# A change to a kernel

A Trainium2 kernel in raw Bass. Each change is traced through the code before it is run; then its result is given, and at the end why.

## The inputs

From the reference program:

~~~python
kernel_name = 'mk_gnn_preln_d4_gnn_r32_2cb539'
~~~

The reference program's inputs, by name, type and shape:

~~~text
x: float32 [3125, 128]
src: int32 [50000]
dst: int32 [50000]
edge_weight: float32 [50000]
L0_gnn_weight: float32 [128, 128]
L0_gnn_bias: float32 [128]
L1_gnn_Wl: float32 [128, 128]
L1_gnn_bl: float32 [128]
L1_gnn_Wr: float32 [128, 128]
L1_gnn_br: float32 [128]
L2_gnn_gat_W0: float32 [8, 128, 16]
L2_gnn_gat_a0_src: float32 [8, 16]
L2_gnn_gat_a0_dst: float32 [8, 16]
L2_gnn_gat_W1: float32 [8, 128, 128]
L2_gnn_gat_a1_src: float32 [8, 128]
L2_gnn_gat_a1_dst: float32 [8, 128]
L2_gnn_gcn_W0: float32 [128, 128]
L2_gnn_gcn_W1: float32 [128, 128]
L3_gnn_t: float32 [10, 128]
L3_gnn_init_weight: float32 [1, 128, 128]
L3_gnn_root_weight: float32 [1, 1, 128, 128]
L3_gnn_bias: float32 [1, 1, 1, 128]
~~~

## The kernel

This version passes the check below. Parts that the changes do not touch are left out, as marked.

~~~python
from contextlib import ExitStack
import concourse.bass as bass
from concourse import mybir
F32, BF16 = mybir.dt.float32, mybir.dt.bfloat16
F32R = mybir.dt.float32r
I32, U32, I16 = mybir.dt.int32, mybir.dt.uint32, mybir.dt.int16
ALU = mybir.AluOpType
ACT = mybir.ActivationFunctionType
AX_X = mybir.AxisListType.X
AX_XY = mybir.AxisListType.XY
P = 128
D = 128
N = 3125
NB = -(-N // P)
NP = NB * P
E = 50000
NC = 392
WIN = 16
H = 8
BC = 8
NBATCH = NC // BC
BIG = 1e30
STEPS = 10
GUARD = 5000
WORDS = 53200
CW = NB * NP // 2
# ... lines 27 to 32 left out
        self.sem, self.n = sem, 0
# ... lines 34 to 41 left out
        self.sem, self.base = sem, base
    def at(self, n):
        return self.base + n
class Signal:
    def __init__(self, sem):
        self.sem, self.end = sem, 0
# ... lines 48 to 56 left out
        self.c0 = c0
# ... lines 58 to 74 left out
    def __init__(self, at, word, end=WORDS):
        self.at, self.word, self.end = at, word, end
# ... lines 77 to 88 left out
def build(nc, a, out):
    ctx = ExitStack()
    with ctx:
        sem = lambda name: ctx.enter_context(nc.semaphore(name))
# ... lines 93 to 96 left out
        def at(word, shape, dt=F32, parts=P):
            n = 1
            for s in shape:
                n *= s
            w = n if dt in (F32, I32, U32) else -(-n // 2)
            assert word + w <= WORDS, (word, w)
            v = arena[0:parts, word:word + w]
            if dt != F32:
                v = v.bitcast(dt)
            if len(shape) == 2:
                v = v.rearrange("p (a b) -> p a b", b=shape[1])
            if len(shape) == 3:
                v = v.rearrange("p (a b c) -> p a b c", b=shape[1], c=shape[2])
            return v
# ... lines 111 to 128 left out
        ident = wide[:, P:2 * P]
# ... lines 130 to 232 left out
        def setup():
# ... lines 234 to 243 left out
            ends, ends_i, behind = s0.get([NB - 1]), s0.get([NB - 1], I32), s0.get([NB - 1])
# ... lines 245 to 406 left out
        l1_product, l1_evicted, l1_agg, l1_degrees = (sem(f"l1_{v}") for v in ("product", "evicted", "agg", "degrees"))
# ... lines 408 to 416 left out
        low_at = keep_end + NP
# ... lines 418 to 441 left out
        NODES = [Node(b) for b in range(NB)]
        FIRST_LATE = next(b for b in range(NB) if NODES[b].slot + 32 > NC)
        QUARTERS = [(b, q) for b in range(FIRST_LATE) for q in range(NLOW // QUAD)]
        def layer0_edges(early):
# ... lines 446 to 474 left out
            LAST = max(NC + 3, max(n.slot for n in NODES) + 17)
# ... lines 476 to 509 left out
            def dve(e):
# ... lines 511 to 528 left out
                def marks(g):
                    c0 = g * BC
# ... lines 531 to 534 left out
                def weigh(g):
                    c0 = g * BC
# ... lines 537 to 568 left out
                def high(n):
                    e.wait_ge(l1_h_made, n.b + 1)
                    ready[n.b] = do(e.tensor_copy(part_of(n.b, 0), Hh[n.k]))
# ... lines 572 to 579 left out
                def low(n):
                    e.wait_ge(own, ready[n.b])
                    e.tensor_tensor(part_of(n.b, 2), R1, part_of(n.b, 1), ALU.subtract).then_inc(l1_split, 1)
# ... lines 583 to 664 left out
            def act(e):
# ... lines 666 to 670 left out
                for c in range(LAST + 1):
# ... lines 672 to 679 left out
                    if 3 <= c < NC + 3:
# ... lines 681 to 689 left out
                        e.activation(first.of(ACC0, j), windows_in(j)[:, 0, 0:WIN], ACT.Copy).then_inc(l0_acc, 1)
# ... lines 691 to 694 left out
                    if c in take_at:
# ... lines 696 to 700 left out
                        e.activation(CT[i % 2], banks[:, 7, :].bitcast(BF16)[:, 0:QUAD * P], ACT.Copy, scale=LARGE, accum_out=indeg_in[:, q, b:b + 1]).then_inc(l1_evicted, 1)
# ... lines 702 to 765 left out
        def layer1_sums(begin, early):
            early.weights = node_weights.use(early.landed)
            AHEAD = 6
# ... lines 769 to 779 left out
            turned_in = lambda t: banks[:, (3, 7)[t % 2], :].bitcast(BF16)
# ... lines 781 to 800 left out
            def pe(e):
                def turn(t):
                    s0, b, q = late[t]
                    if t < 2:
                        e.wait_ge(l1_evicted, base)
                        e.wait_ge(early.added.sem, early.added.at(NB))
                    else:
                        e.wait_ge(l1_evicted, base + t - 1)
                    for s in range(q if s0 == ONE else QUAD):
                        block = C[:, ONE, (b + s) * P:(b + s + 1) * P] if s0 == ONE else C[:, s0 + q * QUAD + s, b * P:(b + 1) * P]
                        x = e.transpose(turned_in(t)[:, s * P:(s + 1) * P], block, identb)
                    x.then_inc(l1_turned, 1)
# ... lines 813 to 835 left out
            def act(e):
                begin(e)
                for t, (s0, b, q) in enumerate(late):
# ... lines 839 to 849 left out
                    if t == first_done:
                        for k in range(NLOW // QUAD):
                            e.wait_ge(l1_product, base + first_done - 2 + k)
                            e.activation(at(agg_at + k * QUAD * P, [QUAD * P]), banks[:, 4 + k, :], ACT.Copy).then_inc(l1_agg, 1)
                    if t == single_done:
                        e.wait_ge(l1_product, base + single_done)
                        e.activation(agg_of(ONE), banks[:, 4, 0:P], ACT.Copy).then_inc(l1_agg, 1)
                for k in range(NLOW // QUAD):
                    e.wait_ge(l1_product, base + len(late) - 2 + k)
                    e.activation(at(keep_end + k * QUAD * P, [QUAD * P]), banks[:, k, :], ACT.Copy).then_inc(l1_agg, 1)
# ... lines 860 to 880 left out
        def layer1_nodes(begin):
# ... lines 882 to 930 left out
            def act(e):
                begin(e)
                for g, (b0, n) in enumerate(groups()):
# ... lines 934 to 937 left out
                    e.activation(Ht[k][:, 0:n * P], banks[:, 6 + k, 0:n * P], ACT.Copy).then_inc(copied.sem, 1)
# ... lines 939 to 983 left out
        def layer1_tables(begin, early):
# ... lines 985 to 1067 left out
            def act(e):
                def copy_rows(g):
# ... lines 1070 to 1073 left out
                    e.activation(Ht[g % 2][:, 0:n * P], banks[:, 6, 0:n * P], ACT.Copy).then_inc(copied.sem, 1)
# ... lines 1075 to 1088 left out
                def tables(g):
# ... lines 1090 to 1093 left out
                    e.activation(H2t[g % 2][:, 0:n * P], banks[:, 7, 0:n * P], ACT.Copy).then_inc(n1_copied, 1)
                    for b in range(b0, b0 + n):
                        e.wait_ge(n1_table, b + 1)
                        e.activation(T0[:, b, :], banks[:, 4 + b % 2, 0:ROW], ACT.Copy).then_inc(n1_rows, 1)
# ... lines 1098 to 1191 left out
        def scores(i, turn, Hn, V, ES, space, begin):
# ... lines 1193 to 1198 left out
            def sp(e):
                begin(e)
                e.dma_start(Wg, gat[i]["W"].rearrange("h f k -> f h k")).then_inc(sc_w, 16)
                for j, k in enumerate(("src", "dst")):
                    if j:
                        e.wait_ge(sc_scaled, 2 * turn + 1)
                    e.dma_start(av.rearrange("p h k -> p (h k)"), gat[i][k].rearrange("h k -> (h k)").partition_broadcast(P)).then_inc(sc_a, 16)
            def pe(e):
                begin(e)
                e.wait_ge(sc_vec, turn + 1)
# ... lines 1209 to 1221 left out
            def act(e):
                for g, (b0, n) in enumerate(groups()):
# ... lines 1224 to 1227 left out
                    e.activation(Ht[k][:, 0:n * P], banks[:, 6 + k, 0:n * P], ACT.Copy).then_inc(copied.sem, 1)
            def dve(e):
                begin(e)
                e.wait_ge(sc_w, 16 * (turn + 1))
                for j in range(2):
                    e.wait_ge(sc_a, 32 * turn + 16 * (j + 1))
                    dve_own.settle(e)
                    e.tensor_tensor(pr, Wg, av, ALU.mult).then_inc(sc_scaled, 1)
                    e.wait_ge(sc_scaled, 2 * turn + j + 1)
# ... lines 1237 to 1246 left out
        def layer2_tables0(begin):
            H2 = at(keep_end, [NB, D])
            space = Space(at, keep_end + NP)
            V, ES = space.get([2 * H]), space.get([NB, 2 * H])
# ... lines 1251 to 1271 left out
        def layer2_edges(i, begin, nodes):
# ... lines 1273 to 1313 left out
            before = lambda ring, k: len(range(k, NBATCH, ring)) if i else 0
# ... lines 1315 to 1354 left out
            def dve(e):
# ... lines 1356 to 1359 left out
                def one_hot(b):
                    c0 = b * BC
                    if b >= RO:
                        e.wait_ge(e2_mm, nc0 + c0 + BC - RO * BC)
                    e.tensor_copy(OH[b % RO][:, :, WIN], SHARED[:, c0:c0 + BC])
                    e.tensor_tensor(OH[b % RO][:, :, 0:WIN], iota_w.unsqueeze(1).broadcast_to([P, BC, WIN]),
                                    REL[:, c0:c0 + BC].unsqueeze(2).broadcast_to([P, BC, WIN]), ALU.is_equal).then_inc(e2_onehot, 1)
                    e.wait_ge(e2_dst[b % 2], 16 * (before(2, b % 2) + b // 2 + 1))
# ... lines 1368 to 1412 left out
                def maxima(b):
                    k4, k3, k2 = b % R4, b % R3, b % 2
                    o = banks[0:64, 3, 0:2]
                    c0 = b * BC
                    if b >= R3:
                        e.wait_ge(e2_mm, nc0 + c0 + BC - R3 * BC)
# ... lines 1419 to 1493 left out
            def pe(e):
# ... lines 1495 to 1503 left out
                def turn(b):
                    e.wait_ge(e2_windows, nb0 + b + 1)
                    if b:
                        e.wait_ge(e2_ot, nb0 + b)
                        e.wait_ge(e2_sum, nb0 + b)
                    e.transpose(banks[:, 0, :].bitcast(BF16)[:, 0:P], OHW[b % 2], identb).then_inc(e2_turned, 1)
# ... lines 1510 to 1515 left out
                def turn_logits(b):
# ... lines 1517 to 1519 left out
                    e.transpose(banks[0:64, 2, 0:P], Z[b % 2], ident).then_inc(e2_zt, 1)
# ... lines 1521 to 1535 left out
                def turn_back(b):
# ... lines 1537 to 1539 left out
                    e.transpose(banks[:, 3, P:P + 64], DF[b % 2], ident[0:64, 0:64]).then_inc(e2_back, 1)
# ... lines 1541 to 1580 left out
            def act(e):
# ... lines 1582 to 1586 left out
                def windows_alone(b):
# ... lines 1588 to 1590 left out
                    e.activation(OHW[b % 2].rearrange("p (c w) -> p c w", w=WIN), OH[b % RO][:, :, 0:WIN], ACT.Copy).then_inc(e2_windows, 1)
                def turned(b):
# ... lines 1593 to 1595 left out
                    e.activation(OT[b % 2], banks[:, 0, :].bitcast(BF16)[:, 0:P], ACT.Copy).then_inc(e2_ot, 1)
                def logits_turned(b):
# ... lines 1598 to 1600 left out
                    e.activation(ZT[b % R3], banks[0:64, 2, 0:P], ACT.Copy).then_inc(e2_ztc, 1)
# ... lines 1602 to 1604 left out
                def turned_back(b):
# ... lines 1606 to 1608 left out
                    e.activation(A[b % R3][:, :, 0:H], banks[:, 3, P:P + 64].rearrange("p (c h) -> p c h", h=H), ACT.Copy).then_inc(e2_a, 1)
                def high_part(b):
# ... lines 1611 to 1615 left out
                    e.activation(AP[k3][:, :, 0, :], A[k3], ACT.Copy).then_inc(e2_hi, 1)
                def keep_shared(g):
# ... lines 1618 to 1622 left out
                    e.activation(SHW[g % 2], weights_in(c)[:, WIN:WIN + 1], ACT.Copy).then_inc(e2_kept, 1)
                def store(c):
# ... lines 1625 to 1632 left out
                    e.activation(first.of(acc, c), sums_in(c)[:, :, 0:WIN], ACT.Copy).then_inc(e2_acc, 1)
                    if c:
                        e.wait_ge(e2_sacc, nc0 + c)
                    e.activation(first.of(SACC, c), weights_in(c)[:, 0:WIN], ACT.Copy).then_inc(e2_sacc, 1)
# ... lines 1637 to 1680 left out
        def layer2_nodes0(begin, rows, turn=0):
            K = D // H
            space = Space(at, node_at)
            SV = space.get([NB, H + 1])
            Wg, Wc = space.get([H, K]), space.get([D])
            EX = space.get([NB, D])
            V = at(node_at, [2 * H])
            ES = at(node_at + 2 * H, [NB, 2 * H])
# ... lines 1689 to 1754 left out
        def layer2_mid(begin):
# ... lines 1756 to 1758 left out
            V, ES, SV = space.get([2 * H]), space.get([NB, 2 * H]), space.get([NB, H + 1])
# ... lines 1760 to 1784 left out
            def pe(e):
# ... lines 1786 to 1798 left out
                def turn(g):
                    b0, n = spans[g]
                    e.wait_ge(made.sem, made.at(g + 1))
                    if g >= 2:
                        e.wait_ge(copied.sem, copied.at(g - 1))
                    for q in range(n):
                        x = e.transpose(banks[:, 6 + g % 2, q * P:(q + 1) * P], X1[:, b0 + q, :], ident)
                    x.then_inc(turned.sem, 1)
# ... lines 1807 to 1824 left out
            def act(e):
# ... lines 1826 to 1836 left out
                def copy(g):
# ... lines 1838 to 1842 left out
                    e.activation(HT[k][:, 0:n * P], banks[:, 6 + k, 0:n * P], ACT.Copy).then_inc(copied.sem, 1)
# ... lines 1844 to 1849 left out
            def dve(e):
# ... lines 1851 to 1855 left out
                e.tensor_reduce(V, PR.rearrange("p a (h k) -> p (a h) k", k=D), AX_X, ALU.add).then_inc(sc_vec, 1)
# ... lines 1857 to 1862 left out
                def scale(g):
# ... lines 1864 to 1894 left out
        def layer2_nodes1(begin, rows):
            space = Space(at, node_at)
            SV = space.get([NB, H + 1])
# ... lines 1898 to 1950 left out
                layer_norm_dve(e, ln, X1, X2, Space(at, ln_at)).then_inc(made.sem, 1)
            return Stage(sp=sp, act=act, dve=dve, pe=pe, done=done)
        t_loaded, t_less, t_exp, t_norm, t_spread, t_made = (sem(f"t_{k}") for k in ("loaded", "less", "exp", "norm", "spread", "made"))
        d_scales = sem("d_scales")
        d_rows_in = [sem(f"d_rows_in{k}") for k in range(2)]
        d_rows_kept, d_diagonal, d_tx, d_mm, d_turned, d_summed = (sem(f"d_{k}") for k in ("rows_kept", "diagonal", "tx", "mm", "turned", "summed"))
        d_hi, d_split, d_even_act, d_even_dve = (sem(f"d_{k}") for k in ("hi", "split", "even_act", "even_dve"))
        HALFW = 448
        RANGES = [(0, 2 * HALFW), (2 * HALFW, 2 * HALFW), (4 * HALFW, 2 * HALFW), (6 * HALFW, HALFW)]
        TILES = 8
        tiles_at = -(-(tables_at + 32) // P) * P - 32
        turned_at = tiles_at + TILES * HALFW
        U_at = turned_at + 2 * 2 * HALFW
        UW = (NB - 1) * 2 * D + D
        scales_at = U_at + UW
        tb_at = tables_at + 2 * NB * 3 * D // 2 + 2 * NB + 10 * D
        tn_at = tb_at + STEPS * D
        TB = at(tb_at, [STEPS, D])
        tn, tm = at(tn_at, [STEPS]), at(tn_at + STEPS, [2])
        end_weights_at = tb_at - 100
        space3 = Space(at, end_weights_at, tb_at + (STEPS - 1) * D)
        end_Wg, end_Wc = space3.get([H, D]), space3.get([D])
        sdeg, dinv, dinvl, dinv2l = (space3.get([NB]) for _ in range(4))
# ... lines 1974 to 1977 left out
        T_even = rounded("counts_even", tiles_at, TILES * HALFW)
        U_parts = rounded("u_parts", U_at, UW)
        def weights_t(begin, bank, room, rows=tuple(range(STEPS))):
# ... lines 1981 to 1992 left out
            def dve(e):
# ... lines 1994 to 2006 left out
                e.tensor_copy(TB[:, rows[0]:, :].rearrange("p k f -> p (k f)"),
                              banks[:, bank:bank + 3, :].rearrange("p a f -> p (a f)")[:, 0:len(rows) * D]).then_inc(t_made, 1)
            return Stage(sp=sp, act=act, dve=dve, pe=pe)
        LAST, HALF = NB - 1, P // 2
# ... lines 2011 to 2015 left out
        def u_part(sb, j, rows=HALF):
            p, w = part_at(sb, j)
            return U_parts[p if sb < LAST else slice(p.start, p.start + rows), w:w + D]
        def u_high(sb, rows=HALF):
            return u_part(sb, 0, rows)
        def rows_of(v, sb, rows=HALF):
            return v if sb < LAST else v[0:rows]
# ... lines 2023 to 2025 left out
        class EndNodes:
            EARLY = NB - 2
# ... lines 2028 to 2063 left out
            def scaled_in(self, h, n, b):
                if b < self.EARLY:
                    return self.sums(h, n, b)
                low = 2 * D + (b - self.EARLY) * D
                return at(U_at, [H + 1, 4 * D])[:, h:h + n, low:low + D]
            def places(self, b, part):
                bank = {NB - 2: (2, 0, 3), NB - 1: (4, 5, 6)}.get(b, (2, 2, 2))[part]
# ... lines 2071 to 2098 left out
            def keep_weights(self, e, b):
                weight_sums, three = self.places(b, 0)
                e.wait_ge(self.product.sem, self.product.at(3 * b + 1))
                e.activation(self.SV[b % 2], weight_sums, ACT.Copy).then_inc(self.raw.sem, 1)
# ... lines 2103 to 2110 left out
            def weigh(self, e, b):
                SV = self.SV[b % 2]
# ... lines 2113 to 2116 left out
            def summed(self, e, b, step):
                do, settle = dve_own.do, lambda: dve_own.settle(e)
                g = self.span_of(b)
                x = self.XB[:, b - self.SPANS[g][0], :]
                heads = lambda h, n: self.scaled_in(h, n, b)
                one = lambda h: heads(h, 1)[:, 0, :]
                if step == 0:
                    self.evicted(e, b, 3)
                settle()
                if step < 2:
                    n = (4, 2)[step]
                    do(e.tensor_tensor(heads(0, n), heads(0, n), heads(n, n), ALU.add))
                if step == 2:
                    do(e.tensor_tensor(one(0), one(0), one(1), ALU.add))
                    settle()
                    do(e.tensor_tensor(one(0), one(0), one(H), ALU.max))
                if step == 3:
                    e.wait_ge(self.x_in.sem, self.x_in.at(16 * (g + 1)))
                    e.tensor_tensor(x, x, one(0), ALU.add).then_inc(self.added.sem, 1)
                    e.wait_ge(self.added.sem, self.added.at(b + 1))
                    do(e.bn_stats(self.stats[b % 2], x))
                if step == 4:
                    do(e.bn_aggr(self.mv[:, b, :], self.stats[b % 2]))
# ... lines 2140 to 2176 left out
            def begin_act(self, e):
                e.wait_ge(self.var.sem, self.var.at(1))
                e.activation(sdeg, dinv2l, ACT.Sqrt).then_inc(self.std.sem, 1)
            def begin_dve(self, e):
                e.tensor_scalar_add(dinv2l, indeg, 1.0).then_inc(self.var.sem, 1)
# ... lines 2182 to 2184 left out
            def degrees(self, e):
# ... lines 2186 to 2191 left out
                e.tensor_scalar_mul(dinv2l, dinv2l, LARGE).then_inc(d_scales, 1)
# ... lines 2193 to 2236 left out
        def layer2_end(ends):
            LATE = (NB - 2, NB - 1)
            G_LATE = ends.NS - 1
            def done(e):
                e.wait_ge(ends.stored.sem, ends.stored.at(16 * ends.NS))
            def sp(e):
                words = lambda b0, b1: slice(b0 * NP // 2, b1 * NP // 2)
                halves = lambda v: v[:, words(0, 18)].rearrange("p (h s w) -> p h s w", s=2, w=NP // 2)
                def returned(j, h0, h1, s):
                    e.dma_start(halves(counts)[:, h0:h1, s, :], halves(adj_rows)[:, h0:h1, s, :]).then_inc(ends.back[j].sem, 16)
                e.wait_ge(ends.made.sem, ends.made.at(G_LATE))
                returned(0, 0, 7, 0)
                e.wait_ge(e2_mm, 2 * NC)
                e.dma_start(counts[:, words(18, 24)], adj_rows[:, words(18, 24)]).then_inc(ends.back[1].sem, 16)
                e.wait_ge(ends.product.sem, ends.product.at(3 * NB))
                e.wait_ge(ends.added.sem, ends.added.at(LATE[0]))
# ... lines 2253 to 2255 left out
                for p in (0, HALF):
                    e.dma_start(counts[p:p + HALF, words(24, 25)], adj_rows[0:HALF, words(24, 25)]).then_inc(ends.back[3].sem, 16)
            def pe(e):
# ... lines 2259 to 2263 left out
                for b in LATE:
                    for k in range(3):
                        ends.products(e, b, k)
                ends.evicted(e, NB - 1, 3)
            def act(e):
                for b in LATE:
                    ends.keep_weights(e, b)
                    for k in range(3):
                        ends.scaled(e, b, k)
            def dve(e):
                for k in range(2, 5):
                    ends.summed(e, LATE[0] - 1, k)
                for b in LATE:
# ... lines 2277 to 2283 stand in the diff
            for s in range(STEPS - 1):
                order = SOURCES if s == 0 else tuple(range(NB))
                if s:
                    plan += [(s, sb, (r,)) for r in range(4) for sb in order[:LAG]]
                plan += [(s, sb, (0, 1, 2, 3)) for sb in order[LAG if s else 0:END]]
                plan += [(s, sb, (r,)) for r in range(4) for sb in order[END:]]
            return plan
        def diffusion(begin, ends):
            VISITS = visits()
            PIECE = [(s, sb, r) for s, sb, ranges in VISITS for r in ranges]
            FULL = 4 * NB
            FIRST = [sum(len(v[2]) for v in VISITS[:i]) for i in range(len(VISITS))]
            COUNT = len(PIECE)
# ... lines 2297 to 2317 stand in the diff
            h_turned, h_copied = node_turned.use(len(PAIRS)), node_copied.use(len(PAIRS))
            product, scaled, made, stored = node_product.use(NGS), node_added.use(NGS), node_made.use(NGS), node_stored[1].use(16 * NGS + 16)
            space = Space(at, turned_at, U_at)
            TX = [space.get([D]) for _ in range(3)]
# ... lines 2322 to 2327 stand in the diff
            space = Space(at, tn_at + STEPS + 2)
            Wi, Bi = space.get([D]), space.get([D])
            DEAD = FULL * last + 4 * -(-NB // 2)
            def turned_sum(r):
                return W[r % 2]
            def tile(n):
                return T_even[:, n % TILES * HALFW:(n % TILES + 1) * HALFW]
            def piece_done(e, n):
                e.wait_ge(d_mm, n + 1)
            def even_columns(sb, r):
                d0, w = RANGES[r]
# ... lines 2339 to 2341 left out
            def even_counts(e, n):
                s, sb, r = PIECE[n]
                if n >= TILES:
                    piece_done(e, n - TILES)
                if s == 0:
                    ends.wait(e, sb)
                into = tile(n)[:, 0:RANGES[3][1]] if r == 3 else tile(n)
# ... lines 2349 to 2356 stand in the diff
                for j, (b, n) in enumerate(PAIRS):
                    if j:
                        e.wait_ge(d_rows_kept, 16 * j)
                    e.wait_ge(h_copied.sem, h_copied.at(j + 1))
                    e.dma_start(turned_rows[:, b * P:(b + n) * P], HS[j % 3][:, 0:n * P]).then_inc(d_rows_kept, 16)
                e.wait_ge(d_tx, NB)
                late = lambda v: v[:, words(14, 18)].rearrange("p (h s w) -> p h s w", s=2, w=NP // 2)[:, :, 0, :]
                e.dma_start(late(counts), late(adj_rows)).then_inc(ends.back[4].sem, 16)
                e.wait_ge(d_rows_kept, 16 * len(PAIRS))
                e.wait_ge(d_split, NB)
                for s in range(STEPS - 1):
                    for r, (d0, w) in enumerate(RANGES):
                        if s == last and r >= 2:
                            e.wait_ge(product.sem, product.at(2 * (r - 1)))
                        elif r >= 2:
                            e.wait_ge(d_turned, turns_made(s, r - 2))
                        elif s:
                            e.wait_ge(d_turned, turns_made(s - 1, r + 2))
                        e.dma_start(turned_sum(r)[:, 0:w], turned_rows[:, d0:d0 + w]).then_inc(d_rows_in[r % 2], 16)
# ... lines 2376 to 2383 left out
            def pool(e):
                def scaled_rows(n):
                    sb = SOURCES[n]
                    e.wait_ge(ends.made.sem, ends.made.at(ends.span_of(sb) + 1))
                    if n >= 3:
                        e.wait_ge(d_split, n - 2)
                    e.tensor_tensor(TX[n % 3], ends.home(sb), TB[:, STEPS - 1, :], ALU.mult).then_inc(d_tx, 1)
                def diagonal(b):
                    if b >= 4:
                        e.wait_ge(h_turned.sem, h_turned.at((b - 4) // 2 + 1))
                    e.tensor_scalar(DG[b % 4], ident, sdeg[:, b:b + 1], None, ALU.mult).then_inc(d_diagonal, 1)
                e.wait_ge(t_made, 1)
                e.wait_ge(d_scales, 2)
                e.wait_ge(ends.product.sem, ends.product.at(3 * NB - 2))
                for n in range(9):
                    scaled_rows(n)
                for b0, n in PAIRS:
# ... lines 2401 to 2404 left out
            def pe(e):
                def matmuls(v):
                    s, sb, ranges = VISITS[v]
                    order = order_of(s)
                    e.wait_ge(d_hi, NB * s + order.index(sb) + 1)
                    e.wait_ge(d_split, NB * s + order.index(sb) + 1)
                    if s == 0:
                        ends.wait(e, sb)
                    parts = 1 if sb == LAST else 2
                    for j in range(parts):
                        weight = U_parts[:, sb * 2 * D + j * D:sb * 2 * D + (j + 1) * D]
                        start, stop = sb == order[0] and j == 0, sb == order[-1] and j == parts - 1
                        for i, r in enumerate(ranges):
                            n = FIRST[v] + i
# ... lines 2419 to 2426 stand in the diff
                            if j == 0:
                                e.wait_ge(d_even_act if by_act(n) else d_even_dve, evens[n])
                            if r < 3:
                                x = e.matmul(banks[:, 2 * r + 1, 0:HALFW], weight, tile(n), start=start, stop=stop)
                            else:
                                x = e.matmul(banks[:, 6, 0:w], weight, tile(n)[:, 0:w], start=start, stop=stop)
                            if j == parts - 1:
                                x.then_inc(d_mm, 1)
                def turn_h(j):
                    b0, n = PAIRS[j]
                    e.wait_ge(d_diagonal, b0 + n)
                    if j:
                        e.wait_ge(h_copied.sem, h_copied.at(j))
# ... lines 2440 to 2458 stand in the diff
                    e.wait_ge(o_weight, 1)
                    for q in range(n):
                        b = b0 + q
                        c0 = b * P - RANGES[r][0]
                        rows = P if b < LAST else N - LAST * P
                        x = e.matmul(banks[0:rows, bank, q * D:(q + 1) * D], turned_sum(r)[:, c0:c0 + rows], Wi, start=True, stop=True)
                    x.then_inc(product.sem, 1)
                for v, (s, sb, ranges) in enumerate(VISITS):
                    matmuls(v)
# ... lines 2468 to 2475 stand in the diff
            def act(e):
                def high_first(n):
                    sb = SOURCES[n]
                    if sb == 1:
# ... lines 2480 to 2492 stand in the diff
                    if j >= 3:
                        e.wait_ge(d_rows_kept, 16 * (j - 2))
                    e.activation(HS[j % 3][:, 0:n * P], banks[:, 7, 0:n * P], ACT.Copy).then_inc(h_copied.sem, 1)
                def scaled_product(g):
                    r, b0, n, bank = GROUPS[g]
# ... lines 2498 to 2500 left out
                    for q in range(n):
                        b = b0 + q
                        rows = P if b < LAST else N - LAST * P
                        x = e.activation(XO[g % 2][0:rows, q, :], banks[0:rows, bank, q * D:(q + 1) * D], ACT.Copy, scale=dinv[0:rows, b:b + 1])
                    x.then_inc(scaled.sem, 1)
                def store(g):
                    r, b0, n, bank = GROUPS[g]
# ... lines 2508 to 2510 left out
                    else:
                        e.dma_start(blocks(out[b0 * P:LAST * P, :]), XR[:, b0:LAST, :]).then_inc(stored.sem, 16)
                        e.dma_start(out[LAST * P:N, :], XR[0:N - LAST * P, LAST, :]).then_inc(stored.sem, 16)
                for n in range(-8, COUNT):
                    m = n + AHEAD
                    if 0 <= m < COUNT and paired[m] and PIECE[m][2] == 0:
                        s, sb, r = PIECE[m]
                        if m + 1 >= TILES:
                            piece_done(e, m + 1 - TILES)
                        if s == 0:
                            ends.wait(e, sb)
                        k = m % TILES * HALFW
                        both = C_even[:, sb, 0:4 * HALFW].rearrange("p (i two) -> p i two", two=2)[:, :, 0]
                        e.activation(T_even[:, k:k + 2 * HALFW], both, ACT.Copy).then_inc(d_even_act, 2)
                    elif 0 <= m < COUNT and by_act(m) and not paired[m]:
                        into, counts = even_counts(e, m)
                        e.activation(into, counts, ACT.Copy).then_inc(d_even_act, 1)
                    ends.late_act(e, n)
                    if n % 2 == 0 and (n + 8) // 2 < NB:
# ... lines 2530 to 2537 stand in the diff
                            store(group_at[n] - 2)
                scaled_product(NGS - 1)
                for g in range(NGS - 3, NGS):
                    store(g)
            def dve(e):
                do, settle = dve_own.do, lambda: dve_own.settle(e)
                def low_first(n):
                    sb = SOURCES[n]
# ... lines 2546 to 2559 stand in the diff
                    d0, w = RANGES[r]
                    rows = turned_sum(r)
                    piece_done(e, FULL * s + range_end[r] - 1)
                    e.wait_ge(d_rows_in[r % 2], 16 * (2 * s + r // 2 + 1))
                    if r == 3:
                        e.scalar_tensor_tensor(rows[:, 0:w], rows[:, 0:w], tn[:, k:k + 1], banks[:, 6, 0:w], ALU.mult, ALU.add).then_inc(d_summed, 1)
                    else:
                        two = rows.rearrange("p (i two) -> p i two", two=2)
                        e.scalar_tensor_tensor(two[:, :, 1], two[:, :, 1], tn[:, k:k + 1], banks[:, 2 * r, 0:HALFW], ALU.mult, ALU.add)
                        e.scalar_tensor_tensor(two[:, :, 0], two[:, :, 0], tn[:, k:k + 1], banks[:, 2 * r + 1, 0:HALFW], ALU.mult, ALU.add).then_inc(d_summed, 1)
                def rows_out(g):
                    r, b0, n, bank = GROUPS[g]
# ... lines 2572 to 2575 left out
                    do(e.tensor_tensor(xo[:, 0:whole, :], xo[:, 0:whole, :], Bi.unsqueeze(1).broadcast_to([P, whole, D]), ALU.add))
                    if whole < n:
                        do(e.tensor_tensor(xo[0:N - LAST * P, whole, :], xo[0:N - LAST * P, whole, :], Bi[0:N - LAST * P], ALU.add))
                    settle()
                    if whole < n:
                        do(e.scalar_tensor_tensor(xr[0:N - LAST * P, whole, :], xo[0:N - LAST * P, whole, :], 0.0, xr[0:N - LAST * P, whole, :], ALU.max, ALU.add))
# ... lines 2582 to 2587 stand in the diff
                        ends.evicted(e, NB - 1, 3)
                        do(e.memset(U_parts[:, LAST * 2 * D:LAST * 2 * D + D].bitcast(F32), 0.0))
                        settle()
                    if 0 <= n + AHEAD < COUNT and not by_act(n + AHEAD):
                        into, counts = even_counts(e, n + AHEAD)
# ... lines 2593 to 2602 stand in the diff
                    if n in group_at and group_at[n]:
                        rows_out(group_at[n] - 1)
                rows_out(NGS - 2)
                rows_out(NGS - 1)
            return Stage(sp=sp, act=act, pool=pool, dve=dve, pe=pe)
        def output(begin):
            space = Space(at, tables_at + NB * 3 * D)
# ... lines 2610 to 2616 left out
            def sp(e):
# ... lines 2618 to 2621 left out
                for g, (b0, n) in enumerate(groups()):
# ... lines 2623 to 2644 left out
            def act(e):
                begin(e)
                for g, (b0, n) in enumerate(groups()):
# ... lines 2648 to 2651 left out
                    e.activation(YT[k][:, 0:n * P], banks[:, k, 0:n * P], ACT.Copy).then_inc(copied.sem, 1)
# ... lines 2653 to 2675 left out
        low = Space(at, ring_at + 2 * NP, CW)
# ... lines 2677 to 2693 left out
        def my(e, turn, value=16):
            e.wait_ge(turn, value)
            e.sem_clear(turn)
# ... lines 2697 to 2738 left out
        def pass_pe(e, kind, i):
            table, cols, key, other = pass_of(kind, i)
            with e.Fori(0, NC):
                my(e, turn_pe)
                e.matmul(banks[:, 0, 0:P], KF.broadcast_to([P, P]), ident, start=True, stop=True).then_inc(turn_dve, 16)
                if kind == MAXIMA:
                    for h in range(cols):
                        my(e, turn_pe)
                        e.matmul(banks[:, 1, 0:P], VA[:, h:h + 1].broadcast_to([P, P]), ident, start=True, stop=True).then_inc(turn_dve, 16)
# ... lines 2748 to 2834 left out
        def any_sums(layer, begin):
# ... lines 2836 to 2853 left out
            def pe(e):
                pass_pe(e, kind, 0)
                for b in range(NB):
                    my(e, turn_pe)
                    e.transpose(banks[:, 0, 0:P], LB0[:, 0:D], ident).then_inc(turn_dve, 16)
# ... lines 2859 to 2879 left out
        def any_attention(i, begin):
# ... lines 2881 to 2893 left out
            def pe(e):
                pass_pe(e, MAXIMA, i)
                pass_pe(e, ATTENTION, i)
                for b in range(NB):
                    for h in range(H + 1):
                        my(e, turn_pe)
                        e.transpose(banks[:, 0, 0:P], LB2[:, h * D:(h + 1) * D], ident).then_inc(turn_dve, 16)
                    my(e, turn_pe)
                    e.transpose(banks[0:H + 1, 0, 0:P], LB2[:, (H + 1) * D:COLS], ident).then_inc(turn_dve, 16)
# ... lines 2903 to 2918 left out
        def any_diffusion(begin):
# ... lines 2920 to 2940 left out
            def dve(e):
# ... lines 2942 to 2951 left out
                e.tensor_tensor(Y, HX, weight(STEPS - 1), ALU.mult).then_inc(turn_dve, 16)
# ... lines 2953 to 2988 left out
        def regular_stages():
# ... lines 2990 to 2994 left out
            ends = EndNodes()
# ... lines 2996 to 3090 left out
~~~

## The check

Each version is built for the chip and then run in the instruction-level simulator with its race detector on. The run must end, and the outputs must be finite and agree with the reference within bounds. A version can fail by a data race, a semaphore race, a deadlock, NaN or inf, wrong values, a read of memory that it has not written, or a refusal by the build. The simulator fills memory that was never written with NaN and refuses most reads of bytes that still belong to an earlier tile.

## Change 1, to the kernel above

~~~diff
--- before.py
+++ after.py
@@ -2277,7 +2277,7 @@
                     ends.weigh(e, b)
             return Stage(sp=sp, act=act, dve=dve, pe=pe, done=done)
         o_weight = sem("o_weight")
-        LAG = 6
+        LAG = 7
         END = NB - LAG
         def visits():
             plan = []
@@ -2297,21 +2297,26 @@
             AHEAD = 5
             assert COUNT == FULL * (STEPS - 1)
             paired = [len(ranges) == 4 for s, sb, ranges in VISITS for r in ranges]
-            by_act = lambda n: PIECE[n][2] < 2 if paired[n] else n % 2 == 0
+            by_act = lambda n: PIECE[n][2] < 2 if paired[n] else n % 3 > 0
             evens = [sum(by_act(m) == by_act(n) for m in range(n + 1)) for n in range(COUNT)]
             range_end = [FULL - LAG * (3 - r) for r in range(4)]
             order_of = lambda s: SOURCES if s == 0 else tuple(range(NB))
             PAIRS = [(b, min(2, NB - b)) for b in range(0, NB, 2)]
             pair_at = {4 * (j + 4) + 3: j for j in range(len(PAIRS))}
-            TURNS = [(0, 0, 4, 0), (0, 4, 3, 1), (1, 7, 4, 2), (1, 11, 3, 3), (2, 14, 4, 4), (2, 18, 3, 7), (3, 21, 4, 6)]
-            NT = len(TURNS)
-            places = [range_end[0] + 1, range_end[0] + 3, range_end[1] + 1, range_end[1] + 3, FULL + 1, FULL + 3, FULL + 5]
-            turn_at = {FULL * s + place: (s, t) for s in range(STEPS - 2) for t, place in enumerate(places)}
-            turns_of = [2, 4, 6, 7]
-            freed = {0: 7, 1: 7, 2: 14, 3: 14, 4: 18, 6: NB}
+            RANGE_BLOCKS = [(0, 7), (7, 7), (14, 7), (21, 4)]
+            QUADS = [(i, j) for j in range(4) for i in range(4)]
+            NQ = len(QUADS)
+            first_end = range_end[0] - 1
+            at_places = lambda rows: {FULL * s + first_end + p: (s, *v) for s in range(STEPS - 2) for p, v in rows}
+            sum_at = at_places([(3, (0,)), (13, (1,)), (27, (2,)), (33, (3,))])
+            sum_at.update({FULL * (STEPS - 2) + range_end[r] - 1: (STEPS - 2, r) for r in range(4)})
+            turn_at = at_places([(p + k, (r, 2 * k)) for r, p in enumerate((5, 19, 34, 48)) for k in range(NQ // 2)])
+            high_at = at_places([(13, (0, 0, 4)), (16, (0, 4, 3)), (27, (1, 7, 4)), (30, (1, 11, 3)), (42, (2, 14, 4)), (45, (2, 18, 3)), (56, (3, 21, 4))])
+            low_at = at_places([(p + k, (b0 + 2 * k, min(2, n - 2 * k))) for p, (b0, n) in zip((15, 29, 44, 58), RANGE_BLOCKS) for k in range(-(-n // 2))])
+            places = [range_end[0] + 1, range_end[0] + 3, range_end[1] + 1, range_end[1] + 3]
             last = STEPS - 2
             GROUPS = [(0, 0, 4, 7), (0, 4, 3, 0), (1, 7, 4, 1), (1, 11, 3, 2), (2, 14, 4, 3), (2, 18, 3, 4), (3, 21, 4, 5)]
-            group_at = {FULL * last + place: g for g, place in enumerate((*places[0:4], range_end[2] + 2, range_end[2] + 4))}
+            group_at = {FULL * last + place: g for g, place in enumerate((*places, range_end[2] + 2, range_end[2] + 4))}
             NGS = len(GROUPS)
             weights = node_weights.use(48)
             rows_in = node_x.use(16)
@@ -2322,6 +2327,7 @@
             DG = [space.get([P]) for _ in range(4)]
             HS = [space.get([2 * P]) for _ in range(3)]
             W = [at(turned_at + k * 2 * HALFW, [2 * HALFW]) for k in range(2)]
+            V = at(end_weights_at, [2 * HALFW // P, P])
             space = Space(at, U_at, U_at + END * 2 * D)
             XR = space.get([NB, D])
             XO = [space.get([4, D]) for _ in range(2)]
@@ -2349,8 +2355,10 @@
                 return into, even_columns(sb, r)
             def turned_in(bank, q, n=P):
                 return banks[0:n, bank, q * P:(q + 1) * P]
+            def turned_row(b, rows):
+                return V[0:rows, b - RANGE_BLOCKS[min(b // 7, 3)][0], :]
             def turns_made(s, r):
-                return NT * s + turns_of[r]
+                return NQ * (4 * s + r + 1)
             def sp(e):
                 begin(e)
                 words = lambda b0, b1: slice(b0 * NP // 2, b1 * NP // 2)
@@ -2419,8 +2427,6 @@
                             d0, w = RANGES[r]
                             if start and s:
                                 e.wait_ge(d_summed, 4 * (s - 1) + r + 1)
-                                if 2 * r in freed:
-                                    e.wait_ge(d_split, NB * s + freed[2 * r])
                             if r < 3:
                                 w0 = sb * NP // 2 + d0 // 2
                                 e.matmul(banks[:, 2 * r, 0:HALFW], weight, C_odd[:, w0:w0 + HALFW], start=start, stop=stop)
@@ -2440,19 +2446,6 @@
                     for q in range(n):
                         x = e.matmul(turned_in(7, q), ends.home(b0 + q), DG[(b0 + q) % 4], start=True, stop=True)
                     x.then_inc(h_turned.sem, 1)
-                def turn(s, t):
-                    r, b0, n, bank = TURNS[t]
-                    e.wait_ge(d_summed, 4 * s + r + 1)
-                    if bank == 7 and s == 0:
-                        e.wait_ge(h_copied.sem, h_copied.at(len(PAIRS)))
-                    elif bank == 7:
-                        e.wait_ge(d_split, NB * s + b0 + n)
-                    for q in range(n):
-                        b = b0 + q
-                        c0 = b * P - RANGES[r][0]
-                        rows = P if b < LAST else HALF
-                        x = e.transpose(turned_in(bank, q, rows), turned_sum(r)[:, c0:c0 + rows], ident)
-                    x.then_inc(d_turned, 1)
                 def products(g):
                     r, b0, n, bank = GROUPS[g]
                     e.wait_ge(d_summed, 4 * last + r + 1)
@@ -2468,8 +2461,6 @@
                     n = FIRST[v] + len(ranges) - 1
                     if n in pair_at:
                         turn_h(pair_at[n])
-                    if n in turn_at:
-                        turn(*turn_at[n])
                     if n in group_at:
                         products(group_at[n])
                 products(NGS - 1)
@@ -2480,13 +2471,11 @@
                         e.wait_ge(ends.added.sem, ends.added.at(NB))
                     e.wait_ge(d_tx, n + 1)
                     e.activation(u_part(sb, 0), rows_of(TX[n % 3], sb), ACT.Copy, scale=rows_of(dinvl, sb)[:, sb:sb + 1]).then_inc(d_hi, 1)
-                def high(s, t):
-                    r, b0, n, bank = TURNS[t]
-                    e.wait_ge(d_turned, NT * s + t + 1)
-                    for q in range(n):
-                        b = b0 + q
+                def high(s, r, b0, n):
+                    e.wait_ge(d_turned, turns_made(s, r))
+                    for b in range(b0, b0 + n):
                         rows = P if b < LAST else HALF
-                        e.activation(u_part(b, 0, rows), turned_in(bank, q, rows), ACT.Copy, scale=rows_of(dinv2l, b, rows)[:, b:b + 1]).then_inc(d_hi, 1)
+                        e.activation(u_part(b, 0, rows), turned_row(b, rows), ACT.Copy, scale=rows_of(dinv2l, b, rows)[:, b:b + 1]).then_inc(d_hi, 1)
                 def kept(j):
                     b0, n = PAIRS[j]
                     e.wait_ge(h_turned.sem, h_turned.at(j + 1))
@@ -2530,8 +2519,8 @@
                         high_first((n + 8) // 2)
                     if n in pair_at:
                         kept(pair_at[n])
-                    if n in turn_at:
-                        high(*turn_at[n])
+                    if n in high_at:
+                        high(*high_at[n])
                     if n in group_at:
                         scaled_product(group_at[n])
                         if group_at[n] >= 2:
@@ -2546,14 +2535,25 @@
                     e.wait_ge(d_hi, n + 1)
                     e.scalar_tensor_tensor(u_part(sb, 1), rows_of(TX[n % 3], sb), rows_of(dinvl, sb)[:, sb:sb + 1], u_high(sb),
                                            ALU.mult, ALU.subtract).then_inc(d_split, 1)
-                def low(s, t):
-                    r, b0, n, bank = TURNS[t]
-                    e.wait_ge(d_turned, NT * s + t + 1)
-                    e.wait_ge(d_hi, NB * (s + 1) + b0 + n)
-                    for q in range(n):
-                        b = b0 + q
+                def turn(s, r, q):
+                    b0, n = RANGE_BLOCKS[r]
+                    e.wait_ge(d_summed, 4 * s + r + 1)
+                    if r:
+                        before = NB * (s + 1) + b0
+                    else:
+                        before = NB * (s + 1)
+                    e.wait_ge(d_hi, before)
+                    e.wait_ge(d_split, before)
+                    for i, j in QUADS[q:q + 2]:
+                        blocks_in = n if r < 3 or j < 2 else n - 1
+                        rows = turned_sum(r).rearrange("p (b d) -> p b d", d=P)
+                        e.transpose(V[32 * j:32 * j + 32, 0:blocks_in, 32 * i:32 * i + 32],
+                                    rows[32 * i:32 * i + 32, 0:blocks_in, 32 * j:32 * j + 32]).then_inc(d_turned, 1)
+                def low(s, b0, n):
+                    for b in range(b0, b0 + n):
                         rows = P if b < LAST else HALF
-                        e.scalar_tensor_tensor(u_part(b, 1, rows), turned_in(bank, q, rows), rows_of(dinv2l, b, rows)[:, b:b + 1], u_high(b, rows),
+                        e.wait_ge(d_hi, NB * (s + 1) + b + 1)
+                        e.scalar_tensor_tensor(u_part(b, 1, rows), turned_row(b, rows), rows_of(dinv2l, b, rows)[:, b:b + 1], u_high(b, rows),
                                                ALU.mult, ALU.subtract).then_inc(d_split, 1)
                 def summed(s, r):
                     k = STEPS - 2 - s
@@ -2582,6 +2582,7 @@
                         settle()
                     e.scalar_tensor_tensor(xr[:, 0:whole, :], xo[:, 0:whole, :], 0.0, xr[:, 0:whole, :], ALU.max, ALU.add).then_inc(made.sem, 1)
                 e.wait_ge(t_norm, 1)
+                e.wait_ge(ends.product.sem, ends.product.at(3 * NB - 2))
                 for n in range(-8, COUNT):
                     ends.late_dve(e, n)
                     if n == 0:
@@ -2593,10 +2594,12 @@
                         e.tensor_copy(into, counts).then_inc(d_even_dve, 1)
                     if n % 2 == 0 and (n + 8) // 2 < NB:
                         low_first((n + 8) // 2)
+                    if n in sum_at:
+                        summed(*sum_at[n])
                     if n in turn_at:
-                        low(*turn_at[n])
-                    if n >= 0 and n % FULL + 1 in range_end:
-                        summed(n // FULL, range_end.index(n % FULL + 1))
+                        turn(*turn_at[n])
+                    if n in low_at:
+                        low(*low_at[n])
                     if n == FULL * 2:
                         e.wait_ge(weights.sem, weights.at(48))
                         e.tensor_tensor(Wi, Wi, Wr, ALU.add).then_inc(o_weight, 1)
~~~

### Trace

1. Hunks in order.
 - `LAG` 6→7, so `END` is 18.
 - `by_act` for unpaired pieces becomes `n % 3 > 0`. `TURNS` and `freed` go; `RANGE_BLOCKS`, `QUADS`, `sum_at`, `high_at`, `low_at` arrive, and `turn_at` is redefined.
 - `V` is seven [P] blocks at `end_weights_at`. `turned_row` and a new `turns_made` are added.
 - PE loses the `freed` wait and `turn`, with its waits on `h_copied` and `d_split`.
 - ACT `high` and DVE `low` read `V`. DVE gains `turn` (two 32x32 transposes per trip), a wait on `ends.product`, and `sum_at` timing.

2. Numbers. FULL is 100 and COUNT 900. `range_end` is [79, 86, 93, 100], `first_end` 78. For s=0 the sums fall at n = 81, 91, 105, 111. Turns fall at 83-90, 97-104, 112-119, 126-133. Highs fall at 91, 94, 105, 108, 120, 123, 134. Lows fall at 93-96, 107-110, 122-125, 136-137. The last turning step is s=7, whose last low is at 837, below 900. `group_at` still gets six keys.

3. Visits. For s=0 there are 18 sources of four pieces (0-71), then tails 72-78, 79-85, 86-92, 93-99. For s=1: r0 of blocks 0-6 at 100-106, r1 at 107-113, r2 at 114-120, r3 at 121-127, blocks 7-17 at 128-171, tails to 199. The piece ending r0 is 178 = 100 + 79 - 1. Paired groups start at multiples of 4, so `m % TILES` is 0 or 4 and the double tile never wraps.

4. Does the new parity break `evens`? `evens[n]` counts same-engine pieces from `by_act`. ACT adds 2 for a pair and 1 otherwise, in order; DVE adds 1. Both loops test `by_act`, so the counts follow.

5. Deadlock? At trip n, DVE evens wait for piece n-3 and ACT pairs for n-2. Piece 100 needs block 0's `d_hi` and `d_split` (trips 91, 93). Piece 104 needs block 4 (94, 95). Piece 107 needs `d_summed` 2 (91), piece 114 needs 3 (105), piece 121 needs 4 (111). Piece 128 needs block 7 (107), piece 156 block 14 (122), piece 175 block 21 (136). Every producer trip comes before the trip at which its engine could block on that piece.

6. ACT against DVE. `high` at 91 waits `d_turned` 16, given by 83-90. Turn r1 at 97 waits `d_hi` 25+7=32, given at 94. High at 105 needs 32 transposes, given by 104. Turn r2 at 112 waits `d_hi` 39, given at 108. Turn r3 at 126 waits 46, given at 123. Low at 124 needs block 18, given at 123. No cycle appears. Turn r0 of s=1 (183) waits for 50, given at 134 and 137.

7. Row buffers W. `sp` refills W[0] for r2 after `turns_made(0, 0)` = 16, which exists by trip 90, before `summed` at 105 waits for the rows. W[1] for r3 needs 32, by 104, before 111. W[0] for s=1 needs 48, by 119, before 181. For the last step the r2 and r3 refills wait on `product`, as before, and its sums sit at `range_end[r]-1` = 878, 885, 892, 899.

8. Transpose content. W has features on partitions and nodes on columns. `V[32 * j:32 * j + 32, 0:blocks_in, 32 * i:32 * i + 32]` takes `rows[32 * i:…, …, 32 * j:…]`. The Trainium skill's VectorE page gives this transpose as independent 32x32 blocks, SBUF to SBUF, and swapping i and j places them as a full 128x128 transpose. For r=3 the width is 448: block 3 holds columns 384-447, j<2 reads exactly those, and j≥2 uses three blocks. `turned_row(24, 64)` reads V[0:64, 3], which j=0 and 1 write for all four i. Nothing unwritten is read. Each instruction has one SBUF tensor input, so the different start quadrants of in and out do not make the hanging two-input form. Whether the builder takes a 3-D operand of 32-wide runs is not stated; every run is one whole block, a regular pattern.

9. V's words. It covers `tb_at-100` to `tb_at+796`. In `space3` `end_Wg` takes 1024 words, to `tb_at+924`, then `end_Wc`, then sdeg and dinv up to `tb_at+1152`. Only `end_Wg` is overlaid. Pool's `TB[:, STEPS - 1, :]` starts at `tb_at+1152`, clear of V. Late readers of `end_Wg` on PE? The first turn follows `piece_done` of piece 78, behind the ending products in PE program order; matmuls complete in order by the skill's TensorE page. Closed.

10. V reuse. Turn r1 waits `d_hi` and `d_split` at 32, so both readers of blocks 0-6 are finished. Turn r0 waits for the whole previous step. `low` has no `d_turned` wait, but its `d_hi` wait names an ACT increment made after ACT saw all 16 transposes. `turn` reads W after `d_summed`, set on the last of the two ordered sum instructions.

11. Overwriting U while PE still uses it. For s≥1, r0 highs (blocks 0-6) follow piece 178, when blocks 0-17 are spent. Blocks 18-20 are rewritten after turn r2, which follows `summed(s, 3)` and therefore the step's last piece. For s=0, r0 highs do not follow the whole tail, so a source among blocks 0-6 in the tail would be overwritten early. `SOURCES` is left out. The passing code rewrote blocks 0-13 while its six-source tail still ran, so those six lie in 14-24; only the newly added `SOURCES[18]` is open, and its value cannot be read. R1 highs follow trip 103, which waits for piece 100, so they are safe for any order.

12. Removed waits. Banks 0-4 and 6 held turns, hence `freed`; with turns off PSUM, `d_summed` alone frees each accumulation bank. Bank 7 is next written by `products(0)` in the last step. PE has by then waited on `d_hi` values that ACT raised after its last `kept` at n=67, so that read is ordered.

13. The last step. XR needs 3200 words and XO 1024, together 4224, within 18*256 = 4608. `DEAD` = 852 means 52 pieces: 28 for blocks 0-6 and 24 for 7-12, thirteen blocks or 3328 words, above XR's 3200. XO lies over blocks 12-16, spent before r0 ends.

14. The added DVE wait for `3 * NB - 2` products: `weigh` for block 24, in the previous DVE stage, already follows the first of PE's products for that block. `places` puts blocks 23 and 24 on separate banks, evicted by ACT. The printed code shows no dependence on DVE's later `late_dve`, though the body of `products` is left out.

15. No fault follows from the printed lines. The riskiest new access is DVE's write of V while ACT may still read it, closed by `e.wait_ge(d_hi, before)` with `e.wait_ge(d_split, before)`. Residual risk lies in the unseen `SOURCES[18]`, which would give a race, and in the builder's view of the 3-D transpose. The forecast is a pass.

Verdict before the run: it passes the check (chance of passing: 76 in 100).

### Result

The version read memory that it had not written, or went out of bounds.

~~~text
RuntimeError: Attempt to read data for sbuf tensor u_parts_51 (id: 9) accessed memory that's potentially conflicting with
  - arena (line 94, 
~~~

## Trying a fix

The message, cut after `arena (line 94,`, says a read of `U_parts` met bytes held through `arena`. The change added `V = at(end_weights_at, [2 * HALFW // P, P])`. Counted from `tables_at`, `V` covers words 10830 to 11726. `tiles_at` lies 0 to 127 words above `tables_at`, and `U_at` is 5376 above `tiles_at`, so `U_parts` ends at 11648 or later. `V` therefore covers source blocks from about 21 to 24. The first `turn`, at trip 83, writes there while PE still has source rows to read. Step 9 compared `V` only with `space3` and `TB[:, STEPS - 1, :]`. A repair that keeps `V` must supply 896 words free in every turning step. Two of the eight even-count tiles are exactly that, and DVE already writes them in this stage; moving `U_at` or growing past `Bi` touches unseen layouts.

~~~diff
--- before.py
+++ after.py
@@ -1958,7 +1958,7 @@
         HALFW = 448
         RANGES = [(0, 2 * HALFW), (2 * HALFW, 2 * HALFW), (4 * HALFW, 2 * HALFW), (6 * HALFW, HALFW)]
-        TILES = 8
+        TILES = 6
         tiles_at = -(-(tables_at + 32) // P) * P - 32
-        turned_at = tiles_at + TILES * HALFW
+        turned_at = tiles_at + (TILES + 2) * HALFW
         U_at = turned_at + 2 * 2 * HALFW
         UW = (NB - 1) * 2 * D + D
@@ -2328,5 +2328,5 @@
             HS = [space.get([2 * P]) for _ in range(3)]
             W = [at(turned_at + k * 2 * HALFW, [2 * HALFW]) for k in range(2)]
-            V = at(end_weights_at, [2 * HALFW // P, P])
+            V = at(tiles_at + TILES * HALFW, [2 * HALFW // P, P])
             space = Space(at, U_at, U_at + END * 2 * D)
             XR = space.get([NB, D])
~~~

`V` now ends exactly at `turned_at`, and no other address moves. Paired pieces start at multiples of 4, so modulo 6 they take slots 0, 2 or 4 and never wrap. With `AHEAD` at 5, ACT waits at trip n for piece n at most, whose counts and parts come from earlier trips. The tighter ring could still deadlock through unseen `late_act` or `late_dve` lines, and `SOURCES[18]` remains unread; both seem unlikely, so a pass is expected. Chance of passing: 80 in 100.

The patched version deadlocked.

~~~text
DeadlockException: Deadlock detected!
simulate(): machine quiescent with 24 timeline(s) still parked — deadlock:
  core 0 I-30584: parked on SemWait { wait: SyncWait { sync_type: semaphore, id: 241, ant_name: Some("d_turned"), wait_mode: sem_ge_imm, wait_value: Some(96), wait_reg: None }, receive_overhead_ns: 8 }
  core 0 I-30585: parked on DeviceAcquire { device: Engine { engine: Activation, component: WAIT_STAGE }, role: OTHER, parts: DeviceParts { mask: 65535, mode: 0 } }
  core 0 I-30586: parked on DeviceAcquire { device: Engine { engine: Activation, component: WAIT_STAGE }, role: OTHER, parts: DeviceParts { mask: 65535, mode: 0 } }
  core 0 I-30587: parked on DeviceAcquire { device: Engine { engine: Activation, component: WAIT_STAGE }, role: OTHER, parts: DeviceParts { mask: 65535, mode: 0 } }
[cut]
~~~

### A second try, on top of the first

The first fault is gone; one it hid now shows. The message, cut at `[cut]`, has Activation parked on `d_turned` at 96. As `turns_made(s, r)` is 16 * (4s + r + 1), 96 is s=1, r=1: the `high` of trip 205. DVE supplies it by `turn` in trips 197 to 204. Inside that span, at `n == FULL * 2`, DVE waits for `weights.at(48)`. The lines that load the weights are left out; likely `sp` issues them behind its refill for s=1, r=3, which waits for the same 96. At trip 200 only 88 stand, so each waits for the other. Before the change that count came from PE near trip 189. A repair can let DVE finish those turns first; in this stage `o_weight` is read only in `products`, from trip 880, so the wait can move.

~~~diff
--- before.py
+++ after.py
@@ -2601,5 +2601,5 @@
                     if n in low_at:
                         low(*low_at[n])
-                    if n == FULL * 2:
+                    if n == FULL * 3:
                         e.wait_ge(weights.sem, weights.at(48))
                         e.tensor_tensor(Wi, Wi, Wr, ALU.add).then_inc(o_weight, 1)
~~~

At trip 300 all turns of s=1 are long done, so `sp` can pass its wait for 96 and the weights can land before DVE asks for them. The next turns of r=1, at 297 to 304, feed only later refills. PE needs `o_weight` 580 trips later. What stays open is the unseen place of `Wr`, which would have to survive another step, and that the loading lines are inferred. Chance of passing: 80 in 100.

The patched version passed the check.

The run confirms both moves together: `V` off `U_parts`, and the weights wait at trip 300; that `sp` loads the weights behind its refill was a guess at left-out lines, and the run bears it out without showing it. To be exact, the awaited turn stood at trip 191 before the change. Turns 297 to 304 do not "feed only later refills": `high` and `low` read them. It is a cure, not run on a chip. It gives up two tiles of the count ring; the added DVE wait on `ends.product`, which seems meant to guard `V` over `end_Wg`, may no longer be needed, but no run without it is shown.

## Why change 1 failed

The simulator refuses most reads under one name of bytes that were last written under another: `U_parts` has its own name, while `V` is a plain view of `arena`. At least 818 of the 896 words of `V` lay inside `U_parts`. Before the change the turned sums stood in PSUM, so the printed lines of the turning steps wrote those words only through `U_parts`. A chip would be harmed (not run): PE would multiply by transposed sums instead of weights.

The second fault follows another rule: an engine may not wait, in its own program order, for something that stands behind work it has yet to do. Before the change PE made the turns, so DVE could stop at trip 200 without holding them back. The change moved the turns to DVE and spread them on both sides of that wait. That the weights load stands behind the refill remains likely, as those lines are left out.

The trace in hindsight. Step 9 failed. It compared `V` with `space3` and concluded "Only `end_Wg` is overlaid". The printed `U_at`, `UW` and `tb_at` put the end of `U_parts` at least 718 words above `tb_at`, so `end_Wg` itself already lay over its late blocks. The starting kernel passes with that overlap, presumably because those weights are spent before the late blocks are written (the lines are left out); `V` is rewritten in each of the eight turning steps. `TB` rows 0 to 6 are overlaid too, which step 9 also missed.

Step 10 treated `V` as conflicting only with its own readers, and step 15 named the wrong access as riskiest. Its "No fault follows from the printed lines" is false too, since the overlap follows from the printed addresses.

Steps 5 to 7 missed the deadlock. They followed the step s=0, where DVE has no weights wait among its turns, and left out the printed wait at `n == FULL * 2`, which falls between the turns of s=1, r=1. The open point on `SOURCES[18]` was no fault in practice, as the patched version keeps `LAG` at 7, and the builder took the 3-D transposes.

To carry over. When a buffer written in every step is placed by absolute address over storage thought dead, compute its word range against every named region that shares the arena, not only the allocation whose base it borrows. When work moves to another engine, check each wait that engine already has, in the step where it stands, against what now depends on the moved work.
